# A change to a kernel

A Trainium2 kernel in raw Bass. Each change is traced through the code before it is run; then its result is given, and at the end why.

## The inputs

From the reference program:

~~~python
kernel_name = 'mk_gnn_resnorm_d2_gnn_r8_fb1a2a'
~~~

The reference program's inputs, by name, type and shape:

~~~text
x: float32 [12500, 128]
src: int32 [400000]
dst: int32 [400000]
edge_attr_64: float32 [400000, 64]
L0_gnn_W: float32 [128, 128]
L0_gnn_b: float32 [128]
L1_gnn_W: float32 [128, 128]
L1_gnn_att_src: float32 [128]
L1_gnn_att_dst: float32 [128]
L1_gnn_bias: float32 [128]
L1_gnn_We: float32 [64, 128]
L1_gnn_be: float32 [128]
~~~

## The kernel

This version passes the check below. Parts that the changes do not touch are left out, as marked.

~~~python
from contextlib import ExitStack
import concourse.bass as bass
from concourse import mybir
F32 = mybir.dt.float32
BF16 = mybir.dt.bfloat16
I32 = mybir.dt.int32
ALU = mybir.AluOpType
ACT = mybir.ActivationFunctionType
AX_X = mybir.AxisListType.X
# ... lines 10 to 23 stand in the diff
def after(eng, sem, count):
    if isinstance(count, int) and count <= 0:
        return
    eng.wait_ge(sem, count)
def ticks(eng, total, unroll, lag, emit):
    whole = total // unroll
    for t in range(unroll):
        emit(0, t)
    with eng.Fori(1, whole) as i:
        for u in range(unroll):
            emit(i, u)
    for t in range(whole * unroll, total + lag):
        emit(t // unroll, t % unroll)
def live(i, u, unroll, lag, total):
    return not isinstance(i, int) or 0 <= unroll * i + u - lag < total
def build(nc, x, src, dst, w0, b0, w1, att_src, att_dst, bias, out):
# ... lines 40 to 45 stand in the diff
    NP = NC * P
    G = E // GE + NB
    G = cdiv(G, U) * U
# ... lines 49 to 56 stand in the diff
    def step_rows(t, s):
        return t[bass.ds(s * (STEP * P), STEP * P), :].rearrange("(q p) f -> p q f", p=P)
    with ExitStack() as ctx:
        def sb(name, shape, dt=F32, to=ctx):
            return to.enter_context(nc.sbuf_tensor(name, shape, dt))
        def psum(name, shape, dt=F32, to=ctx):
            return to.enter_context(nc.psum_tensor(name, shape, dt))
        def sem(name):
            return ctx.enter_context(nc.semaphore(name))
        def sems(name, n):
            return [sem(f"{name}{k}") for k in range(n)]
        iota_row = sb("iota_row", [P, P])
        iota_bf = sb("iota_bf", [P, P], BF16)
        iota_part = sb("iota_part", [P, 1])
        trash = sb("trash", [P, 1])
        ident = sb("ident", [P, P])
        before = sb("before", [P, P])
        upto = sb("upto", [P, P])
        ones = sb("ones", [P, P])
# ... lines 76 to 80 left out
        node3 = sb("node3", [P, NC, 3])
        s_load = sems("s_load_", 2)
        s_iota = sem("s_iota")
        s_const = sem("s_const")
        s_cast = sem("s_cast")
        s_edges_out = sem("s_edges_out")
        s_zero = sem("s_zero")
        s_zero_out = sem("s_zero_out")
        s_bits = sem("s_bits")
        s_split = sem("s_split")
# ... lines 91 to 105 stand in the diff
            zeros = sb("zeros", [P, 25 * D], F32, ph)
            ps_hist = psum("ps_hist", [P, NB], F32, ph)
            with nc.Block() as block:
                @block.sync
# ... lines 110 to 121 stand in the diff
                    rows = NP + P
                    chunk = 25 * P
                    n = 0
                    for k in range(COPIES):
                        for r in range(0, rows, chunk):
                            m = min(chunk, rows - r)
# ... lines 128 to 138 left out
                def _(dve):
                    dve.wait_ge(s_iota, 3)
                    nc.vector.tensor_copy(iota_row[:, :], int_row[:, :]).then_inc(s_const, 1)
                    nc.vector.tensor_copy(iota_bf[:, :], int_row[:, :]).then_inc(s_const, 1)
                    nc.vector.tensor_copy(iota_part[:, :], int_part[:, :]).then_inc(s_const, 1)
                    nc.vector.tensor_copy(block_base[:, :], int_base[:, :]).then_inc(s_const, 1)
                    nc.vector.memset(ones[:, :], 1.0).then_inc(s_const, 1)
# ... lines 146 to 176 stand in the diff
                def _(pe):
                    def count(i, u):
                        b = HB * i + u
# ... lines 180 to 186 stand in the diff
                        last.then_inc(s_counted, 1)
                    for t in range(HB):
                        count(0, t)
                    with pe.Fori(1, BATCHES // HB - 1) as i:
                        for u in range(HB):
# ... lines 192 to 212 left out
        GW = 512
        GPARTS = cdiv(G, GW)
        edge_tab = sb("edge_tab", [P, 4 * G])
        acc = sb("acc", [P, NC * (P + 1)])
        yctx = ExitStack()
        y = sb("y", [P, NC * P], F32, yctx)
        with ExitStack() as ph:
# ... lines 220 to 235 left out
            with nc.Block() as block:
# ... lines 237 to 240 left out
                def _(sp):
# ... lines 242 to 244 left out
                    def load(i, u):
# ... lines 246 to 254 left out
                        else:
                            sp.dma_start(xs[:, u, :, :], step_rows(x, s)).then_inc(s_x[u], 16)
                    ticks(sp, STEPS, 2, 0, load)
                @block.tensor
                def _(pe):
                    pe.matmul(ps_cnt[0:NB, 0:1], hist[:, 0:NB], ones[:, 0:1], start=True, stop=True).then_inc(s_cnt, 1)
# ... lines 261 to 270 left out
                    def step(i, u):
                        s = 2 * i + u
                        if live(i, u, 2, 0, STEPS):
                            last = isinstance(i, int) and s == STEPS - 1
                            pe.wait_ge(s_x[u], 16 * (i + 1) + (16 if last and TAIL // P else 0))
# ... lines 276 to 291 left out
                def _(act):
                    act.wait_ge(s_deg, 1)
                    nc.scalar.activation(root[:, :], dis[:, :], ACT.Sqrt).then_inc(s_sqrt, 1)
                    def copy(i, u):
                        s = 2 * i + u
                        act.wait_ge(s_xt, s + 1)
                        after(act, s_xw, s - 1)
                        nc.scalar.copy(xT[:, u, :], ps_xt[u][:, :]).then_inc(s_xtc, 1)
                    ticks(act, STEPS, 2, 0, copy)
                @block.vector
                def _(dve):
                    nc.vector.tensor_scalar(dis[:, :], hist[:, :], 1.0, None, ALU.add).then_inc(s_deg, 1)
                    dve.wait_ge(s_cnt, 1)
# ... lines 305 to 321 stand in the diff
                    nc.vector.tensor_scalar(past[0:NB, :], gf[0:NB, :], ng[0:NB, 3:4], None,
                                            ALU.is_ge).then_inc(s_past, 1)
                    nc.vector.tensor_scalar(edge_base[0:1, :], gf[0:1, :], float(GE), None,
                                            ALU.mult).then_inc(s_past, 1)
                    dve.wait_ge(s_past, 2)
                    for c in range(GPARTS):
                        w = min(GW, G - c * GW)
                        at = slice(c * GW, c * GW + w)
                        dve.wait_ge(s_tab, 2 * c + 1)
                        nc.vector.tensor_copy(group_block[0:1, at], ps_tab[0:1, 0:w]).then_inc(s_tabc, 1)
                        dve.wait_ge(s_tab, 2 * c + 2)
                        nc.vector.tensor_tensor(edge_base[0:1, at], edge_base[0:1, at], ps_tab[0:1, 0:w],
                                                ALU.add).then_inc(s_tabc, 1)
# ... lines 335 to 341 left out
                    def scale(i, u):
                        s = 2 * i + u
                        dve.wait_ge(s_xw, s + 1)
                        nc.vector.tensor_tensor(xb[:, u, :, :], ps_xw[u][:, :, :],
                                                b0_bc[:, None, :].broadcast_to([P, STEP, D]), ALU.add).then_inc(s_xb, 1)
                        dve.wait_ge(s_xb, s + 1)
                        nc.vector.tensor_tensor(
                            y[:, bass.ds(s * (STEP * P), STEP * P)].rearrange("p (q f) -> p q f", f=D), xb[:, u, :, :],
                            dis[:, bass.ds(s * STEP, STEP)].unsqueeze(2).broadcast_to([P, STEP, D]),
                            ALU.mult).then_inc(s_y, 1)
# ... lines 352 to 357 left out
                    for t in range(LAST // 2 * 2 - 2, LAST - 1):
                        scale(t // 2, t % 2)
                    dve.wait_ge(s_xt, LAST - 1)
                    nc.vector.memset(xs[:, LAST % 2, :, :], 0.0).then_inc(s_xpad, 1)
                    for t in range(LAST - 1, STEPS):
                        scale(t // 2, t % 2)
        s_row = sems("s_row_", U)
# ... lines 365 to 371 stand in the diff
        s_mixc = sem("s_mixc")
        s_msg = sem("s_msg")
        s_msgc = sem("s_msgc")
        s_saved = sem("s_saved")
        s_scat = sems("s_scat_", COPIES)
        H = U // 2
# ... lines 378 to 393 stand in the diff
            with nc.Block() as block:
                @block.sync
                def _(sp):
                    def load(i, u):
# ... lines 398 to 421 stand in the diff
                            pe.wait_ge(s_oh, 2 * CHUNKS * t)
                            after(pe, s_mixc, t - 2)
                            for j in range(CHUNKS):
                                m = pe.matmul(ps_mix[v][:, j * P:(j + 1) * P], oh[:, v, j, :], same[:, v, j, :],
                                              start=True, stop=True)
                            m.then_inc(s_mix, 1)
                        if live(i, u, U, 2, G):
# ... lines 429 to 431 left out
                            after(pe, s_msgc, t - 3)
                            for j in range(CHUNKS):
                                m = pe.matmul(ps_msg[v][:, j, :], mix[:, v, j * P:(j + 1) * P],
                                              y[:, bass.ds(b * P, P)], start=True, stop=True)
                            m.then_inc(s_msg, 1)
# ... lines 437 to 473 stand in the diff
                    def tick(i, u):
                        t = U * i + u
                        if live(i, u, U, 0, G):
# ... lines 477 to 498 stand in the diff
                            k = (CHUNKS * u + j) % COPIES
                            after(pool, s_scat[k], 16 * at_pair(i, u))
                            pool.nop(nofuse=True)
                            pool.indirect_dma_start(sums[k], bass.IndirectOffsetOnAxis(idx[:, v, j:j + 1], 0),
                                                    msg[:, v, j, :], None, compute_op=ALU.add).then_inc(s_scat[k], 16)
                    ticks(pool, G, U, 0, tick)
                    for k in range(COPIES):
                        pool.wait_ge(s_scat[k], 16 * (G * CHUNKS // COPIES))
# ... lines 507 to 511 left out
        s_wcat = sem("s_wcat")
# ... lines 513 to 523 left out
        s_node = sem("s_node")
# ... lines 525 to 527 left out
        with ExitStack() as ph:
# ... lines 529 to 531 left out
            wcat = sb("wcat", [P, D + 2], F32, ph)
# ... lines 533 to 542 left out
            hxs = sb("hxs", [P, 2, STEP, HX], F32, ph)
            ps_t = [psum(f"ps_t{k}", [P, STEP * P], F32, ph) for k in range(2)]
            ps_h = [psum(f"ps_h{k}", [P, 2, 512], F32, ph) for k in range(2)]
            with nc.Block() as block:
# ... lines 547 to 571 left out
                def _(act):
                    act.wait_ge(s_wt, 1)
                    nc.scalar.copy(w1t[:, :], ps_t[0][:, 0:D]).then_inc(s_wtc, 1)
                    def step(i, u):
                        s = 2 * i + u
                        if live(i, u, 2, 0, STEPS):
                            act.wait_ge(s_ag, STEP * (s + 1))
                            nc.scalar.activation(rt[:, u, :], mv[:, u, :, 1], ACT.Sqrt, bias=eps[:, 0:1]).then_inc(s_rt, 1)
                        if live(i, u, 2, 1, STEPS):
# ... lines 581 to 583 left out
                            nc.scalar.copy(x1T[:, v, :], ps_t[v][:, :]).then_inc(s_x1tc, 1)
                            act.wait_ge(s_h, s)
                            if not isinstance(i, int) or s - 1 >= 2:
                                act.wait_ge(s_out1[v], 32 * (i if u else i - 1) if not isinstance(i, int)
                                            else 32 * ((s - 1) // 2))
                                after(act, s_hx1, s - 2)
                            nc.scalar.copy(hxs[:, v, :, :].rearrange("p (a q) f -> p a (q f)", a=2),
                                           ps_h[v][:, :, 0:2 * HX]).then_inc(s_hxc, 1)
                            act.wait_ge(s_hx1, s)
                            act.dma_start(step_rows(hx, s - 1), hxs[:, v, :, :]).then_inc(s_out1[v], 16)
                            act.dma_start(step_rows(x1_dram, s - 1), x1[:, v, :, :]).then_inc(s_out1[v], 16)
                    ticks(act, STEPS, 2, 1, step)
                    act.wait_ge(s_out1[0], 32 * cdiv(STEPS, 2))
                    act.wait_ge(s_out1[1], 32 * (STEPS // 2))
                @block.tensor
                def _(pe):
                    pe.wait_ge(s_wl[0], 16)
                    pe.transpose(ps_t[0][:, 0:D], w1_sb[:, :], ident[:, :]).then_inc(s_wt, 1)
# ... lines 602 to 604 left out
                    pe.matmul(ps_h[0][:, 0, 0:2], w1t[:, :], att[:, :], start=True, stop=True).then_inc(s_wa, 1)
                    pe.wait_ge(s_wcat, 2)
                    def step(i, u):
# ... lines 608 to 614 left out
                        if live(i, u, 2, 1, STEPS):
# ... lines 616 to 619 left out
                            for q in range(STEP):
                                m = pe.matmul(ps_h[v][:, q // 2, q % 2 * HX:q % 2 * HX + HX],
                                              x1T[:, v, q * P:(q + 1) * P], wcat[:, :], start=True, stop=True)
                            m.then_inc(s_h, 1)
                    ticks(pe, STEPS, 2, 1, step)
                @block.vector
                def _(dve):
                    nc.vector.memset(eps[:, :], EPS)
# ... lines 628 to 638 stand in the diff
                        nc.vector.tensor_copy(
                            acc[:, bass.ds(s * (STEP * (P + 1)), STEP * (P + 1))].rearrange("p (q f) -> p q f", f=P + 1),
                            hxs[:, v, :, 0:D + 1]).then_inc(s_node, 1)
                    def step(i, u):
                        s = 2 * i + u
                        if live(i, u, 2, 0, STEPS):
# ... lines 645 to 649 left out
                            nc.vector.tensor_tensor(r0, cs[:, u, 0, :], cs[:, u, 1, :], ALU.add).then_inc(s_sum, 1)
                            nc.vector.tensor_tensor(r1, cs[:, u, 2, :], cs[:, u, 3, :], ALU.add).then_inc(s_sum, 1)
                            dve.wait_ge(s_sum, 3 * s + 2)
                            nc.vector.tensor_tensor(r0, r0, r1, ALU.add).then_inc(s_sum, 1)
                            dve.wait_ge(s_sum, 3 * s + 3)
                            nc.vector.tensor_tensor(r1, r0, y[:, bass.ds(s * (STEP * P), STEP * P)],
                                                    ALU.add).then_inc(s_res, 1)
                            dve.wait_ge(s_res, 3 * s + 1)
                            nc.vector.tensor_tensor(r0q, r1q, dis[:, bass.ds(s * STEP, STEP)].unsqueeze(2).broadcast_to(
                                [P, STEP, D]), ALU.mult).then_inc(s_res, 1)
                            dve.wait_ge(s_res, 3 * s + 2)
                            nc.vector.tensor_tensor(r1, r0, xs[:, u, :], ALU.add).then_inc(s_res, 1)
# ... lines 662 to 675 left out
                            for q in range(STEP):
                                nc.vector.tensor_scalar(x1[:, u, q, :], r1q[:, q, :], mv[:, u, q, 0:1], ri[:, u, q:q + 1],
                                                        ALU.subtract, ALU.mult).then_inc(s_x1n, 1)
# ... lines 679 to 682 left out
                    with dve.Fori(1, (STEPS - 1) // 2) as i:
                        for u in range(2):
                            step(i, u)
                    nc.vector.memset(xs[:, (STEPS - 1) % 2, :], 0.0).then_inc(s_pad0, 1)
# ... lines 687 to 712 stand in the diff
        s_acc = sem("s_acc")
# ... lines 714 to 728 stand in the diff
                @block.gpsimd
                def _(pool):
                    def tick(i, u):
                        t = U * i + u
# ... lines 733 to 741 left out
                def _(act):
                    def tick(i, u):
                        t = U * i + u
                        if live(i, u, U, 0, G):
                            v = u % 2
                            act.wait_ge(s_mask, CHUNKS * (t + 1))
# ... lines 748 to 770 stand in the diff
                def _(pe):
                    def tick(i, u):
# ... lines 773 to 803 stand in the diff
                            for j in range(CHUNKS):
# ... lines 805 to 851 stand in the diff
                    ticks(dve, G, U, LA, tick)
        s_bias = sem("s_bias")
        s_rd = sem("s_rd")
        s_xin = sems("s_xin_", 2)
# ... lines 856 to 862 left out
        with ExitStack() as ph:
# ... lines 864 to 873 left out
            with nc.Block() as block:
                @block.sync
                def _(sp):
                    sp.dma_start(bias_bc[:, :], bias.rearrange("(o f) -> o f", o=1).broadcast_to([P, D])
                                 ).then_inc(s_bias, 16)
                    def load(i, u):
                        s = 2 * i + u
                        after(sp, s_o, 3 * (s - 1))
                        sp.dma_start(xs[:, u, :, :], step_rows(x1_dram, s)).then_inc(s_xin[u], 16)
                    ticks(sp, STEPS, 2, 0, load)
                @block.scalar
                def _(act):
                    def root(i, u):
                        s = 2 * i + u
                        act.wait_ge(s_oa, STEP * (s + 1))
                        nc.scalar.activation(rt[:, u, :], mv[:, u, :, 1], ACT.Sqrt, bias=eps[:, 0:1]).then_inc(s_ort, 1)
# ... lines 890 to 900 left out
                    act.wait_ge(s_store[1], 16 * (STEPS // 2))
# ... lines 902 to 956 left out
~~~

## The check

Each version is built for the chip and then run in the instruction-level simulator with its race detector on. The run must end, and the outputs must be finite and agree with the reference within bounds. A version can fail by a data race, a semaphore race, a deadlock, NaN or inf, wrong values, a read of memory that it has not written, or a refusal by the build. The simulator fills memory that was never written with NaN and refuses most reads of bytes that still belong to an earlier tile.

## Change 1, to the kernel above

~~~diff
--- before.py
+++ after.py
@@ -10,14 +10,15 @@
 P = 128
 CHUNKS = 2
 GE = CHUNKS * P
-U = 6
+U = 8
 COPIES = 4
 STEP = 4
-MASKED = -1e36
+MASKED = 1e36
 SLOPE = 0.2
 EPS = 1e-5
-HT = 5
-HB = 5
+TINY = 2.0 ** -12
+HT = 4
+HB = 4
 HX = P + 2
 def cdiv(a, b):
     return -(-a // b)
@@ -40,6 +41,7 @@
     N, D = x.shape
     E = src.shape[0]
     ET = E // P
+    ETP = cdiv(ET, HT * HB) * HT * HB
     NB = cdiv(N, P)
     STEPS = cdiv(NB + 1, STEP)
     NC = STEPS * STEP
@@ -49,8 +51,7 @@
     EP = E + GE
     TAIL = N - (STEPS - 1) * STEP * P
     assert D == P and E % P == 0 and NB < P and 0 < TAIL < STEP * P
-    assert (ET // HT) % HB == 0 and ET % HT == 0
-    edges = nc.dram_tensor("edges", (EP, 2), F32, kind="Internal").ap()
+    edges = nc.dram_tensor("edges", (2, EP, 2), BF16, kind="Internal").ap()
     sums = [nc.dram_tensor(f"sums{k}", (NP + P, D), F32, kind="Internal").ap() for k in range(COPIES)]
     hx = nc.dram_tensor("hx", (NP, HX), F32, kind="Internal").ap()
     x1_dram = nc.dram_tensor("x1_dram", (NP, D), F32, kind="Internal").ap()
@@ -91,15 +92,17 @@
         s_onehot = sem("s_onehot")
         s_counted = sem("s_counted")
         s_hist = sem("s_hist")
-        BATCHES = ET // HT
+        BATCHES = ETP // HT
         with ExitStack() as ph:
             src_i = sb("src_i", [P, ET], I32, ph)
             dst_i = sb("dst_i", [P, ET], I32, ph)
-            bits = sb("bits", [P, 2, ET], I32, ph)
-            lohi = sb("lohi", [P, 2, ET], F32, ph)
-            pairs = sb("pairs", [P, ET, 2], F32, ph)
-            pad_pairs = sb("pad_pairs", [1, GE, 2], F32, ph)
-            onehots = sb("onehots", [P, HB, HT, P + NB], BF16, ph)
+            bits = sb("bits", [P, 3, ET], I32, ph)
+            lohi = sb("lohi", [P, 2, ETP], BF16, ph)
+            parts = sb("parts", [P, 2, ET, 2], BF16, ph)
+            pad_parts = sb("pad_parts", [1, 2, GE, 2], BF16, ph)
+            iota_rep = sb("iota_rep", [P, P, HT], BF16, ph)
+            onehots = sb("onehots", [P, HB, P + NB, HT], BF16, ph)
+            earlier = sb("earlier", [P, P], F32, ph)
             int_row = sb("int_row", [P, P], I32, ph)
             int_part = sb("int_part", [P, 1], I32, ph)
             int_base = sb("int_base", [P, NC], I32, ph)
@@ -110,12 +113,13 @@
                 def _(sp):
                     sp.dma_start(dst_i[:, :], dst.rearrange("(p t) -> p t", p=P)).then_inc(s_load[0], 16)
                     sp.dma_start(src_i[:, :], src.rearrange("(p t) -> p t", p=P)).then_inc(s_load[1], 16)
-                    sp.wait_ge(s_cast, 4)
-                    sp.dma_start(edges[0:E, :].rearrange("(p t) c -> p (t c)", p=P),
-                                 pairs[:, :, :].rearrange("p t c -> p (t c)")).then_inc(s_edges_out, 16)
-                    sp.dma_start(edges[E:EP, :].rearrange("(o t) c -> o (t c)", o=1),
-                                 pad_pairs[:, :, :].rearrange("p t c -> p (t c)")).then_inc(s_edges_out, 16)
-                    sp.wait_ge(s_edges_out, 32)
+                    sp.wait_ge(s_cast, 8)
+                    for k in range(2):
+                        sp.dma_start(edges[k, 0:E, :].rearrange("(p t) c -> p (t c)", p=P),
+                                     parts[:, k, :, :].rearrange("p t c -> p (t c)")).then_inc(s_edges_out, 16)
+                        sp.dma_start(edges[k, E:EP, :].rearrange("(o t) c -> o (t c)", o=1),
+                                     pad_parts[:, k, :, :].rearrange("p t c -> p (t c)")).then_inc(s_edges_out, 16)
+                    sp.wait_ge(s_edges_out, 64)
                 @block.scalar
                 def _(act):
                     act.wait_ge(s_zero, 1)
@@ -146,31 +150,46 @@
                     nc.vector.memset(hist[:, :], 0.0).then_inc(s_const, 1)
                     dve.wait_ge(s_const, 6)
                     nc.vector.tensor_scalar(trash[:, :], iota_part[:, :], float(NP), None, ALU.add).then_inc(s_const, 1)
-                    for tile, op in ((ident, ALU.is_equal), (before, ALU.is_lt), (upto, ALU.is_ge)):
+                    for tile, op in ((ident, ALU.is_equal), (earlier, ALU.is_lt), (upto, ALU.is_ge)):
                         nc.vector.tensor_scalar(tile[:, :], iota_row[:, :], iota_part[:, 0:1], None, op).then_inc(s_const, 1)
+                    dve.wait_ge(s_const, 10)
+                    nc.vector.tensor_scalar(before[:, :], earlier[:, :], TINY, 1.0, ALU.mult, ALU.add).then_inc(s_const, 1)
+                    nc.vector.tensor_copy(iota_rep[:, :, :], iota_row[:, :].unsqueeze(2).broadcast_to([P, P, HT])
+                                          ).then_inc(s_const, 1)
                     dve.wait_ge(s_load[0], 16)
                     nc.vector.tensor_scalar(bits[:, 0, :], dst_i[:, :], P - 1, None, ALU.bitwise_and).then_inc(s_bits, 1)
                     nc.vector.tensor_scalar(bits[:, 1, :], dst_i[:, :], P.bit_length() - 1, None,
                                             ALU.arith_shift_right).then_inc(s_bits, 1)
+                    nc.vector.memset(lohi[:, :, ET:ETP], float(P)).then_inc(s_split, 1)
                     dve.wait_ge(s_bits, 2)
-                    nc.vector.tensor_copy(lohi[:, :, :], bits[:, :, :]).then_inc(s_split, 1)
-                    nc.vector.tensor_copy(pairs[:, :, 1], dst_i[:, :]).then_inc(s_cast, 1)
-                    dve.wait_ge(s_load[1], 16)
-                    nc.vector.tensor_copy(pairs[:, :, 0], src_i[:, :]).then_inc(s_cast, 1)
-                    nc.vector.memset(pad_pairs[:, :, 0], float(N)).then_inc(s_cast, 1)
-                    nc.vector.memset(pad_pairs[:, :, 1], float(2 * NP)).then_inc(s_cast, 1)
-                    dve.wait_ge(s_split, 1)
+                    nc.vector.tensor_copy(lohi[:, :, 0:ET], bits[:, 0:2, :]).then_inc(s_split, 1)
+                    dve.wait_ge(s_const, 12)
+                    dve.wait_ge(s_split, 2)
                     def onehot(i, u):
                         b = HB * i + u
                         after(dve, s_counted, b - HB + 1)
-                        for j in range(HT):
-                            t = b * HT + j
-                            nc.vector.tensor_scalar(onehots[:, u, j, 0:P], iota_bf[:, :], lohi[:, 0, bass.ds(t, 1)],
-                                                    None, ALU.is_equal)
-                            last = nc.vector.tensor_scalar(onehots[:, u, j, P:P + NB], iota_bf[:, 0:NB],
-                                                           lohi[:, 1, bass.ds(t, 1)], None, ALU.is_equal)
+                        for k, at, n in ((0, 0, P), (1, P, NB)):
+                            last = nc.vector.tensor_tensor(
+                                onehots[:, u, at:at + n, :], iota_rep[:, 0:n, :],
+                                lohi[:, k, None, bass.ds(b * HT, HT)].broadcast_to([P, n, HT]), ALU.is_equal)
                         last.then_inc(s_onehot, 1)
                     ticks(dve, BATCHES, HB, 0, onehot)
+                    high = ~(P - 1)
+                    dve.wait_ge(s_load[1], 16)
+                    nc.vector.tensor_scalar(bits[:, 1, :], dst_i[:, :], high, None, ALU.bitwise_and).then_inc(s_bits, 1)
+                    nc.vector.tensor_scalar(bits[:, 2, :], src_i[:, :], high, None, ALU.bitwise_and).then_inc(s_bits, 1)
+                    dve.wait_ge(s_bits, 4)
+                    nc.vector.tensor_copy(parts[:, 0, :, 1], bits[:, 1, :]).then_inc(s_cast, 1)
+                    nc.vector.tensor_copy(parts[:, 1, :, 1], bits[:, 0, :]).then_inc(s_cast, 1)
+                    nc.vector.tensor_copy(parts[:, 0, :, 0], bits[:, 2, :]).then_inc(s_cast, 1)
+                    dve.wait_ge(s_cast, 3)
+                    nc.vector.tensor_scalar(bits[:, 0, :], src_i[:, :], P - 1, None, ALU.bitwise_and).then_inc(s_bits, 1)
+                    dve.wait_ge(s_bits, 5)
+                    nc.vector.tensor_copy(parts[:, 1, :, 0], bits[:, 0, :]).then_inc(s_cast, 1)
+                    nc.vector.memset(pad_parts[:, 0, :, 0], float(N // P * P)).then_inc(s_cast, 1)
+                    nc.vector.memset(pad_parts[:, 1, :, 0], float(N % P)).then_inc(s_cast, 1)
+                    nc.vector.memset(pad_parts[:, 0, :, 1], float(2 * NP)).then_inc(s_cast, 1)
+                    nc.vector.memset(pad_parts[:, 1, :, 1], 0.0).then_inc(s_cast, 1)
                     dve.wait_ge(s_counted, BATCHES)
                     nc.vector.tensor_copy(hist[:, 0:NB], ps_hist[:, :]).then_inc(s_hist, 1)
                 @block.tensor
@@ -180,7 +199,7 @@
                         pe.wait_ge(s_onehot, b + 1)
                         for j in range(HT):
                             last = nc.tensor.matmul(
-                                ps_hist[:, :], onehots[:, u, j, 0:P], onehots[:, u, j, P:P + NB],
+                                ps_hist[:, :], onehots[:, u, 0:P, j], onehots[:, u, P:P + NB, j],
                                 start=isinstance(i, int) and i == 0 and u == 0 and j == 0,
                                 stop=isinstance(i, int) and b == BATCHES - 1 and j == HT - 1,
                                 skip_group_check=True)
@@ -305,17 +324,17 @@
                     nc.vector.tensor_copy(ng[0:NB, 0:1], ps_cnt[0:NB, 0:1]).then_inc(s_ng, 1)
                     nc.vector.tensor_scalar(ng_i[0:NB, 0:1], ps_cnt[0:NB, 0:1], float(GE - 1), None,
                                             ALU.add).then_inc(s_bits, 1)
-                    dve.wait_ge(s_bits, 3)
+                    dve.wait_ge(s_bits, 6)
                     nc.vector.tensor_scalar(ng_i[0:NB, 1:2], ng_i[0:NB, 0:1], GE.bit_length() - 1, None,
                                             ALU.arith_shift_right).then_inc(s_bits, 1)
-                    dve.wait_ge(s_bits, 4)
+                    dve.wait_ge(s_bits, 7)
                     nc.vector.tensor_copy(ng[0:NB, 1:2], ng_i[0:NB, 1:2]).then_inc(s_ng, 1)
                     dve.wait_ge(s_ng, 2)
                     nc.vector.scalar_tensor_tensor(out=ng[0:NB, 2:3], in0=ng[0:NB, 1:2], scalar=-float(GE),
                                                    in1=ng[0:NB, 0:1], op0=ALU.mult, op1=ALU.add).then_inc(s_ng, 1)
                     dve.wait_ge(s_giota, 1)
                     nc.vector.tensor_copy(gf[:, :], gi[:, :]).then_inc(s_split, 1)
-                    dve.wait_ge(s_split, 2)
+                    dve.wait_ge(s_split, 3)
                     dve.wait_ge(s_incl, 1)
                     nc.vector.tensor_copy(ng[0:NB, 3:4], ps_cnt[0:NB, 1:2]).then_inc(s_ng, 1)
                     dve.wait_ge(s_ng, 4)
@@ -365,7 +384,8 @@
         s_bc = sem("s_bc")
         s_cols = sem("s_cols")
         s_oh = sem("s_oh")
-        s_dup = sem("s_dup")
+        s_ones = sem("s_ones")
+        s_whole = sem("s_whole")
         s_tg = sem("s_tg")
         s_idx = sem("s_idx")
         s_mix = sem("s_mix")
@@ -378,16 +398,17 @@
         def at_pair(i, u, lag=0):
             return H * i + (u - lag) // 2
         with ExitStack() as ph:
-            rows = sb("rows", [1, U, GE, 2], F32, ph)
-            cols = sb("cols", [P, 2, 2 * CHUNKS], F32, ph)
+            rows = sb("rows", [2, U, GE, 2], BF16, ph)
+            ones_bf = sb("ones_bf", [2, P], BF16, ph)
+            cols = sb("cols", [P, 4, 2 * CHUNKS], F32, ph)
             oh = sb("oh", [P, 2, CHUNKS, P], BF16, ph)
             same = sb("same", [P, 2, CHUNKS, P], BF16, ph)
-            junk = sb("junk", [P, 2, CHUNKS, P], BF16, ph)
             dup = sb("dup", [P, 2, CHUNKS], F32, ph)
+            dup_i = sb("dup_i", [P, 2, CHUNKS], I32, ph)
             tg = sb("tg", [P, 2, CHUNKS], F32, ph)
-            idx = sb("idx", [P, 2, CHUNKS], I32, ph)
+            idx = sb("idx", [P, 4, CHUNKS], I32, ph)
             mix = sb("mix", [P, 2, CHUNKS * P], F32, ph)
-            msg = sb("msg", [P, 2, CHUNKS, D], F32, ph)
+            msg = sb("msg", [P, 4, CHUNKS, D], F32, ph)
             ps_bc = [psum(f"ps_bc{k}", [P, 512], F32, ph) for k in range(2)]
             ps_mix = [psum(f"ps_mix{k}", [P, CHUNKS * P], F32, ph) for k in range(2)]
             ps_msg = [psum(f"ps_msg{k}", [P, CHUNKS, D], F32, ph) for k in range(2)]
@@ -398,24 +419,25 @@
                         g = U * i + u
                         first = sp.value_load(group_edge[0:1, bass.ds(g, 1)], min_val=0, max_val=E)
                         after(sp, s_bc, g - U + 1)
-                        sp.dma_start(rows[0:1, u, :, :].rearrange("o e c -> o (e c)"),
-                                     edges[bass.ds(first, GE), :].rearrange("(o e) c -> o (e c)", o=1)
+                        sp.dma_start(rows[:, u, :, :].rearrange("o e c -> o (e c)"),
+                                     edges[:, bass.ds(first, GE), :].rearrange("o e c -> o (e c)")
                                      ).then_inc(s_row[u], 16)
                     ticks(sp, G, U, 0, load)
                 @block.tensor
                 def _(pe):
+                    pe.wait_ge(s_ones, 1)
                     def tick(i, u):
                         t = U * i + u
                         if live(i, u, U, 0, G):
                             pe.wait_ge(s_row[u], 16 * (i + 1))
-                            after(pe, s_tg, t - 1)
+                            after(pe, s_oh, 2 * CHUNKS * (t - 1))
                             ps = ps_bc[u % 2]
                             for c in range(2):
                                 for j in range(CHUNKS):
                                     k = GE + CHUNKS * c + j
-                                    pe.matmul(ps[:, k:k + 1], rows[0:1, u, j * P:(j + 1) * P, c], ones[0:1, 0:1],
+                                    pe.matmul(ps[:, k:k + 1], rows[:, u, j * P:(j + 1) * P, c], ones_bf[:, 0:1],
                                               start=True, stop=True)
-                            pe.matmul(ps[:, 0:GE], ones[0:1, :], rows[0:1, u, :, 0], start=True,
+                            pe.matmul(ps[:, 0:GE], ones_bf[:, :], rows[:, u, :, 0], start=True,
                                       stop=True).then_inc(s_bc, 1)
                         if live(i, u, U, 1, G):
                             v = (u - 1) % 2
@@ -437,37 +459,37 @@
                     ticks(pe, G, U, 2, tick)
                 @block.vector
                 def _(dve):
+                    nc.vector.memset(ones_bf[:, :], 1.0).then_inc(s_ones, 1)
                     def tick(i, u):
                         t = U * i + u
-                        v = u % 2
+                        v, v4 = u % 2, u % 4
                         ps = ps_bc[v]
                         b = dve.value_load(group_block[0:1, bass.ds(t, 1)], min_val=0, max_val=NB)
+                        after(dve, s_saved, t - 3)
                         dve.wait_ge(s_bc, t + 1)
-                        after(dve, s_saved, t - 1)
-                        nc.vector.tensor_copy(cols[:, v, 0:CHUNKS], ps[:, GE:GE + CHUNKS]).then_inc(s_cols, 1)
-                        nc.vector.tensor_scalar(cols[:, v, CHUNKS:2 * CHUNKS], ps[:, GE + CHUNKS:GE + 2 * CHUNKS],
+                        nc.vector.tensor_copy(cols[:, v4, 0:CHUNKS], ps[:, GE:GE + CHUNKS]).then_inc(s_cols, 1)
+                        nc.vector.tensor_scalar(cols[:, v4, CHUNKS:2 * CHUNKS], ps[:, GE + CHUNKS:GE + 2 * CHUNKS],
                                                 block_base[:, bass.ds(b, 1)], None, ALU.subtract).then_inc(s_cols, 1)
+                        after(dve, s_mix, t - 1)
                         dve.wait_ge(s_cols, 2 * (t + 1))
-                        after(dve, s_mix, t - 1)
-                        for j in range(CHUNKS):
-                            nc.vector.tensor_scalar(same[:, v, j, :], ps[:, j * P:(j + 1) * P], cols[:, v, j:j + 1],
-                                                    None, ALU.is_equal).then_inc(s_oh, 1)
-                            nc.vector.tensor_scalar(oh[:, v, j, :], iota_bf[:, :],
-                                                    cols[:, v, CHUNKS + j:CHUNKS + j + 1], None,
-                                                    ALU.is_equal).then_inc(s_oh, 1)
                         for j in range(CHUNKS):
                             nc.vector.scalar_tensor_tensor(
-                                out=junk[:, v, j, :], in0=ps[:, j * P:(j + 1) * P], scalar=cols[:, v, j:j + 1],
+                                out=same[:, v, j, :], in0=ps[:, j * P:(j + 1) * P], scalar=cols[:, v4, j:j + 1],
                                 in1=before[:, :], op0=ALU.is_equal, op1=ALU.mult,
-                                accum_out=dup[:, v, j:j + 1]).then_inc(s_dup, 1)
-                        dve.wait_ge(s_dup, CHUNKS * (t + 1))
-                        nc.vector.tensor_scalar(tg[:, v, :], dup[:, v, :], 0.0, trash[:, 0:1], ALU.is_gt,
-                                                ALU.mult).then_inc(s_tg, 1)
+                                accum_out=dup[:, v, j:j + 1]).then_inc(s_oh, 1)
+                            nc.vector.tensor_scalar(oh[:, v, j, :], iota_bf[:, :],
+                                                    cols[:, v4, CHUNKS + j:CHUNKS + j + 1], None,
+                                                    ALU.is_equal).then_inc(s_oh, 1)
+                        dve.wait_ge(s_oh, 2 * CHUNKS * (t + 1))
+                        nc.vector.tensor_copy(dup_i[:, v, :], dup[:, v, :]).then_inc(s_whole, 1)
+                        dve.wait_ge(s_whole, t + 1)
+                        nc.vector.tensor_tensor(tg[:, v, :], dup[:, v, :], dup_i[:, v, :], ALU.not_equal).then_inc(s_tg, 1)
+                        for j in range(CHUNKS):
+                            after(dve, s_scat[(CHUNKS * u + j) % COPIES], 16 * (at_pair(i, u) - 1))
                         dve.wait_ge(s_tg, t + 1)
-                        for j in range(CHUNKS):
-                            after(dve, s_scat[(CHUNKS * u + j) % COPIES], 16 * at_pair(i, u))
-                        nc.vector.tensor_tensor(idx[:, v, :], tg[:, v, :], cols[:, v, 0:CHUNKS],
-                                                ALU.max).then_inc(s_idx, 1)
+                        nc.vector.scalar_tensor_tensor(out=idx[:, v4, :], in0=tg[:, v, :], scalar=trash[:, 0:1],
+                                                       in1=cols[:, v4, 0:CHUNKS], op0=ALU.mult,
+                                                       op1=ALU.max).then_inc(s_idx, 1)
                     ticks(dve, G, U, 0, tick)
                 @block.scalar
                 def _(act):
@@ -477,22 +499,22 @@
                             v = u % 2
                             act.wait_ge(s_cols, 2 * (t + 1))
                             act.nop(nofuse=True)
-                            nc.scalar.copy(edge_tab[:, bass.ds(4 * t, 4)], cols[:, v, :]).then_inc(s_saved, 1)
+                            nc.scalar.copy(edge_tab[:, bass.ds(4 * t, 4)], cols[:, u % 4, :]).then_inc(s_saved, 1)
                             act.wait_ge(s_mix, t + 1)
                             after(act, s_msg, t - 1)
                             nc.scalar.copy(mix[:, v, :], ps_mix[v][:, :]).then_inc(s_mixc, 1)
                         if live(i, u, U, 1, G):
                             v = (u - 1) % 2
+                            for j in range(CHUNKS):
+                                after(act, s_scat[(CHUNKS * (u - 1) + j) % COPIES], 16 * (at_pair(i, u, 1) - 1))
                             act.wait_ge(s_msg, t)
-                            for j in range(CHUNKS):
-                                after(act, s_scat[(CHUNKS * (u - 1) + j) % COPIES], 16 * at_pair(i, u, 1))
-                            nc.scalar.copy(msg[:, v, :, :], ps_msg[v][:, :, :]).then_inc(s_msgc, 1)
+                            nc.scalar.copy(msg[:, (u - 1) % 4, :, :], ps_msg[v][:, :, :]).then_inc(s_msgc, 1)
                     ticks(act, G, U, 1, tick)
                 @block.gpsimd
                 def _(pool):
                     def tick(i, u):
                         t = U * i + u
-                        v = u % 2
+                        v = u % 4
                         pool.wait_ge(s_idx, t + 1)
                         pool.wait_ge(s_msgc, t + 1)
                         for j in range(CHUNKS):
@@ -628,11 +650,11 @@
                     dve.wait_ge(s_wl[0], 16)
                     nc.vector.tensor_copy(wcat[:, 0:D], w1_sb[:, :]).then_inc(s_wcat, 1)
                     dve.wait_ge(s_wa, 1)
-                    nc.vector.tensor_copy(wcat[:, D:D + 2], ps_h[0][:, 0, 0:2]).then_inc(s_wcat, 1)
+                    nc.vector.tensor_scalar(wcat[:, D:D + 2], ps_h[0][:, 0, 0:2], -1.0, None, ALU.mult).then_inc(s_wcat, 1)
                     def nodes(v, s):
                         dve.wait_ge(s_hxc, s + 1)
                         nc.vector.tensor_copy(node3[:, bass.ds(s * STEP, STEP), 0], hxs[:, v, :, D]).then_inc(s_node, 1)
-                        nc.vector.tensor_copy(node3[:, bass.ds(s * STEP, STEP), 2], hxs[:, v, :, D + 1]).then_inc(s_node, 1)
+                        nc.vector.tensor_copy(node3[:, bass.ds(s * STEP, STEP), 1], hxs[:, v, :, D + 1]).then_inc(s_node, 1)
                         dve.wait_ge(s_node, 3 * s + 2)
                         nc.vector.memset(hxs[:, v, :, D], 1.0).then_inc(s_hx1, 1)
                         dve.wait_ge(s_hx1, s + 1)
@@ -687,26 +709,22 @@
                     for t in range((STEPS - 1) // 2 * 2, STEPS + 1):
                         step(t // 2, t % 2)
                     dve.wait_ge(s_node, 3 * STEPS)
-                    nc.vector.tensor_tensor(node3[:, :, 2], node3[:, :, 0], node3[:, :, 2], ALU.add).then_inc(s_node, 1)
-                    nc.vector.tensor_scalar(node3[:, :, 1], node3[:, :, 0], SLOPE, None, ALU.mult).then_inc(s_node, 1)
+                    nc.vector.tensor_tensor(node3[:, :, 1], node3[:, :, 0], node3[:, :, 1], ALU.add).then_inc(s_node, 1)
+                    dve.wait_ge(s_node, 3 * STEPS + 1)
+                    nc.vector.scalar_tensor_tensor(out=node3[:, :, 2], in0=node3[:, :, 1], scalar=SLOPE,
+                                                   in1=node3[:, :, 1], op0=ALU.mult, op1=ALU.min).then_inc(s_node, 1)
                     dve.wait_ge(s_node, 3 * STEPS + 2)
-                    nc.vector.scalar_tensor_tensor(out=node3[:, :, 2], in0=node3[:, :, 2], scalar=SLOPE,
-                                                   in1=node3[:, :, 2], op0=ALU.mult, op1=ALU.max).then_inc(s_node, 1)
-                    dve.wait_ge(s_node, 3 * STEPS + 3)
         yctx.close()
         s_ix = sem("s_ix")
         s_gath = [sems(f"s_gath{u}_", CHUNKS) for u in range(U)]
         s_mask = sem("s_mask")
         s_sc = sem("s_sc")
         s_sct = sem("s_sct")
-        s_mx = sem("s_mx")
         s_z = sem("s_z")
-        s_lk = sem("s_lk")
-        s_mn = sem("s_mn")
+        s_leaky = sem("s_leaky")
+        s_low = sem("s_low")
         s_shift = sem("s_shift")
-        s_mup = sem("s_mup")
         s_exp = sem("s_exp")
-        s_wt2 = sem("s_wt2")
         s_we = sem("s_we")
         s_wec = sem("s_wec")
         s_agg = sem("s_agg")
@@ -714,15 +732,16 @@
         with ExitStack() as ph:
             gidx = sb("gidx", [P, U, CHUNKS], I32, ph)
             rows = sb("grows", [P, U, CHUNKS, HX], F32, ph)
-            mask = sb("mask", [P, 3, CHUNKS, P], F32, ph)
+            mask = sb("mask", [P, 4, CHUNKS, P], BF16, ph)
             sc = sb("sc", [P, 2, CHUNKS, P], F32, ph)
-            mx = sb("mx", [P, 2, 4], F32, ph)
-            shift = sb("shift", [P, 2, 3], F32, ph)
-            ex = sb("ex", [P, 2, 2, CHUNKS * P], F32, ph)
-            fade = sb("fade", [P, 3], F32, ph)
+            z = sb("z", [P, 2, CHUNKS * P], F32, ph)
+            lz = sb("lz", [P, 2, CHUNKS * P], F32, ph)
+            low = sb("low", [P, 2, 1], F32, ph)
+            shift = sb("shift", [P, 2, 2], F32, ph)
             wt = sb("wt", [P, 2, CHUNKS * P], F32, ph)
+            fade = sb("fade", [P, 4], F32, ph)
             we = sb("we", [P, 2, CHUNKS * P], F32, ph)
-            ps_s = [psum(f"ps_s{k}", [P, CHUNKS * P], F32, ph) for k in range(2)]
+            ps_s = [psum(f"ps_s{k}", [P, CHUNKS * P], F32, ph) for k in range(4)]
             ps_w = [psum(f"ps_w{k}", [P, CHUNKS * P], F32, ph) for k in range(2)]
             ps_a = [psum(f"ps_a{k}", [P, P + 1], F32, ph) for k in range(2)]
             with nc.Block() as block:
@@ -748,23 +767,21 @@
                             after(act, s_sct, t - 1)
                             for j in range(CHUNKS):
                                 act.wait_ge(s_gath[u][j], 16 * (i + 1))
-                                nc.scalar.activation(sc[:, v, j, :], mask[:, u % 3, j, :], ACT.Identity,
+                                nc.scalar.activation(sc[:, v, j, :], mask[:, u % 4, j, :], ACT.Identity,
                                                      bias=rows[:, u, j, D + 1:D + 2]).then_inc(s_sc, 1)
                         if live(i, u, U, 1, G):
                             v = (u - 1) % 2
-                            act.wait_ge(s_shift, t)
-                            after(act, s_wt2, t - 2)
-                            after(act, s_acc, t - 3)
-                            nc.scalar.activation(ex[:, v, 0, :], ps_s[v][:, :], ACT.Exp,
-                                                 bias=shift[:, v, 0:1]).then_inc(s_exp, 1)
-                            nc.scalar.activation(ex[:, v, 1, :], ps_s[v][:, :], ACT.Exp, bias=shift[:, v, 1:2],
-                                                 scale=SLOPE).then_inc(s_exp, 1)
-                            w = (u - 1) % 3
-                            nc.scalar.activation(fade[:, w:w + 1], shift[:, v, 2:3], ACT.Exp).then_inc(s_exp, 1)
+                            after(act, s_we, t - 2)
+                            after(act, s_acc, t - 4)
+                            act.wait_ge(s_shift, 2 * t)
+                            nc.scalar.activation(wt[:, v, :], lz[:, v, :], ACT.Exp, bias=shift[:, v, 0:1],
+                                                 scale=-1.0).then_inc(s_exp, 1)
+                            w = (u - 1) % 4
+                            nc.scalar.activation(fade[:, w:w + 1], shift[:, v, 1:2], ACT.Exp).then_inc(s_exp, 1)
                         if live(i, u, U, 2, G):
                             v = u % 2
+                            after(act, s_agg, t - 3)
                             act.wait_ge(s_we, t - 1)
-                            after(act, s_agg, t - 3)
                             nc.scalar.copy(we[:, v, :], ps_w[v][:, :]).then_inc(s_wec, 1)
                     ticks(act, G, U, 2, tick)
                 @block.tensor
@@ -773,31 +790,31 @@
                         t = U * i + u
                         if live(i, u, U, 0, G):
                             v = u % 2
+                            after(pe, s_z, t - 3)
                             pe.wait_ge(s_sc, CHUNKS * (t + 1))
-                            after(pe, s_exp, 3 * (t - 1))
                             for j in range(CHUNKS):
-                                m = pe.transpose(ps_s[v][:, j * P:(j + 1) * P], sc[:, v, j, :], ident[:, :])
+                                m = pe.transpose(ps_s[u % 4][:, j * P:(j + 1) * P], sc[:, v, j, :], ident[:, :])
                             m.then_inc(s_sct, 1)
-                        if live(i, u, U, 1, G):
-                            v = (u - 1) % 2
-                            pe.wait_ge(s_wt2, t)
-                            after(pe, s_wec, t - 2)
+                        if live(i, u, U, 2, G):
+                            v = u % 2
+                            after(pe, s_wec, t - 3)
+                            pe.wait_ge(s_exp, 2 * (t - 1) - 1)
                             for j in range(CHUNKS):
                                 m = pe.transpose(ps_w[v][:, j * P:(j + 1) * P], wt[:, v, j * P:(j + 1) * P],
                                                  ident[:, :])
                             m.then_inc(s_we, 1)
-                        if live(i, u, U, 2, G):
-                            v, w = u % 2, (u - 2) % U
-                            pe.wait_ge(s_wec, t - 1)
-                            after(pe, s_acc, t - 3)
+                        if live(i, u, U, 3, G):
+                            v, w = (u - 3) % 2, (u - 3) % U
+                            after(pe, s_acc, t - 4)
+                            pe.wait_ge(s_wec, t - 2)
                             for j in range(CHUNKS):
                                 m = pe.matmul(ps_a[v][:, :], we[:, v, j * P:(j + 1) * P], rows[:, w, j, 0:P + 1],
                                               start=(j == 0), stop=(j == CHUNKS - 1))
                             m.then_inc(s_agg, 1)
-                    ticks(pe, G, U, 2, tick)
+                    ticks(pe, G, U, 3, tick)
                 @block.vector
                 def _(dve):
-                    LM, LP, LA = 3, 4, 5
+                    LM, LA = 3, 6
                     def tick(i, u):
                         t = U * i + u
                         if live(i, u, U, 0, G):
@@ -805,47 +822,39 @@
                                 after(dve, s_gath[u][j], 16 * i)
                             dve.nop(nofuse=True)
                             nc.vector.tensor_copy(gidx[:, u, :], edge_tab[:, bass.ds(4 * t, CHUNKS)]).then_inc(s_ix, 1)
-                            after(dve, s_sc, CHUNKS * (t - 2))
+                            after(dve, s_sc, CHUNKS * (t - 3))
                             for j in range(CHUNKS):
-                                nc.vector.tensor_scalar(mask[:, u % 3, j, :], iota_row[:, :],
+                                nc.vector.tensor_scalar(mask[:, u % 4, j, :], iota_bf[:, :],
                                                         edge_tab[:, bass.ds(4 * t + CHUNKS + j, 1)], MASKED,
                                                         ALU.not_equal, ALU.mult).then_inc(s_mask, 1)
                         if live(i, u, U, LM, G):
                             g = t - LM
-                            v = (u - LM) % 2
+                            v, w = (u - LM) % 2, (u - LM) % 4
                             b = dve.value_load(group_block[0:1, bass.ds(g, 1)], min_val=0, max_val=NB)
                             dve.wait_ge(s_sct, g + 1)
-                            nc.vector.tensor_reduce(mx[:, v, 0:1], ps_s[v][:, :], AX_X, ALU.max).then_inc(s_mx, 1)
-                            dve.wait_ge(s_mx, g + 1)
-                            nc.vector.tensor_tensor(mx[:, v, 1:2], mx[:, v, 0:1], node3[:, bass.ds(b, 1), 0],
-                                                    ALU.add).then_inc(s_z, 1)
+                            nc.vector.tensor_scalar(z[:, v, :], ps_s[w][:, :], node3[:, bass.ds(b, 1), 0],
+                                                    node3[:, bass.ds(b, 1), 1], ALU.add, ALU.min,
+                                                    accum_out=low[:, v, :]).then_inc(s_z, 1)
+                            after(dve, s_exp, 2 * (g - 1))
                             dve.wait_ge(s_z, g + 1)
-                            nc.vector.scalar_tensor_tensor(out=mx[:, v, 2:3], in0=mx[:, v, 1:2], scalar=SLOPE,
-                                                           in1=mx[:, v, 1:2], op0=ALU.mult, op1=ALU.max
-                                                           ).then_inc(s_lk, 1)
-                            dve.wait_ge(s_lk, g + 1)
-                            after(dve, s_mup, g)
-                            nc.vector.tensor_tensor(mx[:, v, 3:4], mx[:, v, 2:3], node3[:, bass.ds(b, 1), 2],
-                                                    ALU.max).then_inc(s_mn, 1)
-                            dve.wait_ge(s_mn, g + 1)
-                            after(dve, s_exp, 3 * (g - 1))
-                            nc.vector.tensor_scalar(shift[:, v, :], node3[:, bass.ds(b, 1), :].rearrange("p o c -> p (o c)"),
-                                                    mx[:, v, 3:4], None, ALU.subtract).then_inc(s_shift, 1)
-                            dve.wait_ge(s_shift, g + 1)
+                            nc.vector.scalar_tensor_tensor(out=shift[:, v, 0:1], in0=low[:, v, :], scalar=SLOPE,
+                                                           in1=low[:, v, :], op0=ALU.mult, op1=ALU.min
+                                                           ).then_inc(s_shift, 1)
+                            nc.vector.scalar_tensor_tensor(out=lz[:, v, :], in0=z[:, v, :], scalar=SLOPE,
+                                                           in1=z[:, v, :], op0=ALU.mult, op1=ALU.min
+                                                           ).then_inc(s_leaky, 1)
+                            nc.vector.tensor_copy(node3[:, bass.ds(b, 1), 1], low[:, v, :]).then_inc(s_low, 1)
+                            dve.wait_ge(s_leaky, g + 1)
+                            nc.vector.tensor_tensor(shift[:, v, 1:2], shift[:, v, 0:1], node3[:, bass.ds(b, 1), 2],
+                                                    ALU.subtract).then_inc(s_shift, 1)
+                            dve.wait_ge(s_shift, 2 * (g + 1))
                             dve.nop(nofuse=True)
-                            nc.vector.tensor_copy(node3[:, bass.ds(b, 1), 2], mx[:, v, 3:4]).then_inc(s_mup, 1)
-                        if live(i, u, U, LP, G):
-                            g = t - LP
-                            v = (u - LP) % 2
-                            dve.wait_ge(s_exp, 3 * (g + 1))
-                            after(dve, s_we, g - 1)
-                            nc.vector.tensor_tensor(wt[:, v, :], ex[:, v, 0, :], ex[:, v, 1, :], ALU.max).then_inc(s_wt2, 1)
+                            nc.vector.tensor_copy(node3[:, bass.ds(b, 1), 2], shift[:, v, 0:1]).then_inc(s_low, 1)
                         if live(i, u, U, LA, G):
                             g = t - LA
-                            v, w = (u - LA) % 2, (u - LA) % 3
+                            v, w = (u - LA) % 2, (u - LA) % 4
                             b = dve.value_load(group_block[0:1, bass.ds(g, 1)], min_val=0, max_val=NB)
                             a = acc[:, bass.ds(b * (P + 1), P + 1)]
-                            after(dve, s_acc, g)
                             dve.wait_ge(s_agg, g + 1)
                             nc.vector.scalar_tensor_tensor(out=a, in0=a, scalar=fade[:, w:w + 1], in1=ps_a[v][:, :],
                                                            op0=ALU.mult, op1=ALU.add).then_inc(s_acc, 1)
~~~

### Trace

1. Hunks in order.
- Constants: U 6→8, HT and HB 5→4, MASKED made positive, TINY added.
- `edges` becomes two bf16 planes. `ETP` pads the edge tiles.
- Phase 1: `bits` gets 3 planes, `parts`, `iota_rep` and `earlier` are new, and `onehots` is reshaped; counts on `s_const`, `s_bits`, `s_split`, `s_cast` move.
- Group setup: `s_bits` and `s_split` thresholds are raised.
- Message phase: two-partition `rows`, `ones_bf`, 4-slot `cols`, `idx`, `msg`; a new duplicate test through `dup_i`; `s_dup` goes.
- Node phase: `wcat` is negated and `node3` columns change meaning.
- Attention phase: 4-slot `mask`, `ps_s`, `fade`; new `z`, `lz`, `low`; PE lag 3, vector lag 6; `after(dve, s_acc, g)` is removed.

2. Phase 1 counts. `s_bits` reaches 2, then 4, then 5. `bits[:, 1, :]` is rewritten only after `dve.wait_ge(s_split, 2)`, so `lohi` has consumed it. `bits[:, 0, :]` is rewritten after `dve.wait_ge(s_cast, 3)`. Casts total 3 + 1 + 4 = 8, which is what `sp.wait_ge(s_cast, 8)` asks, and four DMAs give 64. In setup, ng_i makes `s_bits` 6 then 7, and gf makes `s_split` 3. All agree.

3. Are bf16 parts exact? High parts are multiples of 128. With NB < 128 the quotient fits in 7 bits, low parts are below 128, and 2*NP is a multiple of 256 with a factor of at most 128. All are exact, and the K=2 matmul adds the planes in fp32. The pad of `lohi` is 128.0, which no iota entry equals. Whether ETP exceeds ET depends on E.

4. Message phase slots. PE tick t reuses `ps_bc[u % 2]` of group t-2 after `s_oh` reaches 4(t-1), so all four products of that group are done. `cols` slot t-4 is free under `after(dve, s_saved, t - 3)`. `same` and `oh` wait for `s_mix` t-1. `ones_bf` is covered by `pe.wait_ge(s_ones, 1)`.

5. Can `idx` or `msg` be overwritten under a scatter? For i=1, u=0, at_pair is 4, so the wait is 16*3: three earlier scatters on that semaphore are done, covering group 4, whose slot 0 is reused by group 8. For ACT lag 1 at i=1, u=0, at_pair gives 3, the wait is 32, so groups 1 and 3 are done; group 7 reuses slot 3. The Pool still waits for 16*at_pair before each scatter, so one DMA at a time feeds each semaphore.

6. Duplicate test: `before` holds 1 or 1+2^-12, so `dup` is n + k/4096 with k at most 127. The fraction stays below 0.04, the int copy gives n, and `not_equal` flags k > 0. `same` in bf16 rounds to 1. Values hold if the accumulator keeps fp32, as its fp32 destination suggests.

7. Attention algebra. `wcat` negated makes scores -e. min(0.2z, z) equals -leaky(e). ACT computes exp(-lz + shift0), and fade is exp(new shift0 - old shift0). A masked z near 1e36 gives exp of about -2e35, which is zero. Does `ALU.min` with `accum_out` clamp `z` itself by the old minimum? The intended reading is a reduction seeded by the second scalar; no printed line settles the builder's meaning, so some risk stays.

8. Attention slots. `ps_s[u % 4]` is reused after `s_z` t-3 (group t-4 read). Banks are 4+2+2 = 8. `wt` waits `s_we` t-2, `ps_w` waits `s_wec` t-3, `we` waits `s_agg` t-3, `ps_a` waits `s_acc` t-4, `fade` waits `s_acc` t-4: each covers its previous user. PE waits only for 2g+1 exps, yet the vector engine reads `fade`, exp number 2g+2. The chain goes through `s_wec`, whose ACT copy stands behind the fade exp in a strict FIFO queue, so it closes.

9. `node3` carried between groups. Column 1 is written by the `low` copy. The later `shift` subtraction increments `s_shift`, and `dve.wait_ge(s_shift, 2 * (g + 1))` follows it, so the copy has finished before the next group's `z`. Column 2 is written last in group g. Group g+1 reads it only after waits on its own `s_z` and `s_leaky`, produced by instructions behind that write. Completion in queue order is already used by onehot, where only the last write increments.

10. Now `acc`. The update has `in0=a` and `out=a`, so group g reads what group g-1 wrote when both have the same block. The old guard was `after(dve, s_acc, g)`; only `dve.wait_ge(s_agg, g + 1)` remains. Does that imply acc(g-1)? PE handles agg(g) at its tick g+3 and waits `s_acc` 4 behind, g-1. That covers groups up to g-2 only. The ACT copy and exp for g depend on shift(g), made at vector tick g+3, while acc(g-1) is issued at tick g+5. So `s_agg` does not order it.

11. Middle trip, t=20: acc(13) ends tick 19. Tick 20 then runs the LM part for group 17 and waits on `s_z`, `s_leaky` and `s_shift` from instructions behind acc(13). Then acc(14) starts. In the steady state the guard really is redundant.

12. Last trips: `ticks(dve, G, U, LA, tick)` with LA = 6 runs t = G to G+5. LM is live while t-3 < G, so up to t = G+2. At tick G+2, acc(G-4) is issued after the LM part. At tick G+3 only the LA part is live: value_load, `s_agg` wait, acc(G-3). Ticks G+4 and G+5 give acc(G-2) and acc(G-1) likewise. Between these updates stands no vector datapath instruction and no wait that reports the previous update.

13. Are the addresses equal? G counts E // GE + NB rounded up to 8, so the tail normally holds padding groups, whose edge pairs are pad values; they should share one trailing block, so all four updates hit one `acc` slice. The lines filling `group_block` are partly left out. The Trainium skill's VectorE page says that the pipeline drain does not make a same-engine read-after-write safe and that a semaphore removes the stale read. The value_load carries no completion signal for the earlier update.

14. Deadlock: DVE tick t needs sct(t-3) and agg(t-6); PE tick t-3 needs acc only up to t-8 and ACT tick t-4. No cycle appears in the printed lines. The Pool gather lines are left out.

15. Weighing: the removed `s_acc` wait leaves three unordered read-after-write pairs on `acc` in the drain ticks, present on every schedule when the tail groups share a block. The accumulator meaning in step 7 is weaker. The forecast is a data race on `acc`, in ticks G+3 to G+5.

Verdict before the run: it fails with a data race (chance of passing: 24 in 100).

### Result

The version failed with a data race.

~~~text
RaceCondition: Single-core race (core 0)
READ(acc) without proper synchronization with prior op WRITE(acc) which is DVE instruction #33862, but this READ is only synchronized with DVE instructions through #33860.
Prior Instruction I-5028 : DVE TensorScalarPtr out=[dt.float32@acc_set:R[DVE_tmp_5026][[12900, 128], [1, 129]]] in=[dt.float32@acc_set:R[DVE_tmp_5026][[12900, 128], [1, 129]], dt.float32@fade_set:[[4, 128], [1, 1]], dt.float32@ps_a0_set:[[129, 128], [1, 129]]] op0=AluOpType.mult reverse0=False op1=AluOpType.add reverse1=False apply_transpose=False is_tensor_scalar_addr=False is_scalar_tensor_tensor=True is_tensor_tensor_scan=False negate_second_output=False  update:S[s_acc]++1
Current Instruction I-5045 : DVE TensorScalarPtr out=[dt.float32@acc_set:R[DVE_tmp_5043][[12900, 128], [1, 129]]] in=[dt.float32@acc_set:R[DVE_tmp_5043][[12900, 128], [1, 129]], dt.float32@fade_set+1:[[4, 128], [1, 1]], dt.float32@ps_a1_set:[[129, 128], [1, 129]]] op0=AluOpType.mult reverse0=False op1=AluOpType.add reverse1=False apply_transpose=False is_tensor_scalar_addr=False is_scalar_tensor_tensor=True is_tensor_tensor_scan=False negate_second_output=False  update:S[s_acc]++1
~~~

## Trying a fix

Step 12 found this: the writer is `DVE instruction #33862`, I-5028 with `fade_set` and `ps_a0_set`, and the reader I-5045 has `fade_set+1` and `ps_a1_set`. These slots fit groups G-4 and G-3. The reader is synchronized only through #33860, so `after(dve, s_acc, g)` must return.

~~~diff
--- before.py
+++ after.py
@@ -856,4 +856,5 @@
                             b = dve.value_load(group_block[0:1, bass.ds(g, 1)], min_val=0, max_val=NB)
                             a = acc[:, bass.ds(b * (P + 1), P + 1)]
+                            after(dve, s_acc, g)
                             dve.wait_ge(s_agg, g + 1)
                             nc.vector.scalar_tensor_tensor(out=a, in0=a, scalar=fade[:, w:w + 1], in1=ps_a[v][:, :],
~~~

Group g now waits until `s_acc` counts updates 0 to g-1, so each read of `acc` follows the previous write, in the last ticks too. The vector engine issued those updates earlier, so no cycle or new count arises, and no space is used. The race stood near the end of the attention phase, so little unseen code remains there; the open risk is wrong values from the `min` accumulator or the final phase. Chance of passing: 86 in 100.

The patched version passed the check.

The run confirms that the restored wait removes the reported race and that no other fault stops the check; the patched version was not run on a chip. The patch cures the fault. While the LM part is live, its waits already order these updates, so the wait adds no order there. The patch gives up only the change's removal of this wait; no other overlap is lost. That the race stood late rests on matching slots, not on a printed group number.

## Why change 1 failed

The Trainium skill's VectorE page decides the case: the pipeline drain does not make a same-engine read-after-write safe. Before the change, `after(dve, s_acc, g)` made each update of `acc` wait for the completion of the one before it, in the drain ticks as well. A chip could read stale sums; not run.

The trace in hindsight. Steps 10 to 13 decided it, step 12 above all. Step 14 leaves out a need: `pe.wait_ge(s_sc, CHUNKS * (t + 1))` makes PE tick t-3 wait for the first part of ACT tick t-3 also, not only for ACT tick t-4. That part stands before the `s_shift` wait of its tick; no cycle follows, and the patched version runs to the end. Step 13 partly rested on left-out `group_block` lines when it took the tail groups to share a block; the reported conflict fits that, though the register values are not printed. Step 7's doubt about `ALU.min` with `accum_out` is settled for the simulator, since the patched version keeps those lines and its values agree. The fade ordering of step 8 and the `node3` ordering of step 9 also stand unchanged in the patched version.

To carry over. When a wait that orders a same-engine read after a write is removed from a software-pipelined loop because other stages' waits cover it, check the fill and drain ticks in which those stages are not live.
